# A change to a kernel

A Trainium2 kernel in raw Bass. Each change is traced through the code before it is run; then its result is given, and at the end why.

## The inputs

From the reference program:

~~~python
kernel_name = 'mk_sandwich_d1_jaxref_r8_6673c6'
_drawn_inputs = setup_inputs
def setup_inputs(seed: int=0):
    np.random.seed(seed)
    _w = jnp.asarray
    def _L0_attn_setup():
        import jax, jax.numpy as jnp
        import numpy as np
        N_FILTERS = 128
        N_HEADS = 16
        key = jax.random.key(seed)
        k1, k2, k3 = jax.random.split(key, 3)
        x = jax.random.normal(k1, (8, 128, N_FILTERS), dtype=jnp.float32)
        w_qkv = jax.random.normal(k2, (N_FILTERS, N_FILTERS * 3), dtype=jnp.float32) * (0.02 / N_FILTERS) ** 0.5
        w_out = jax.random.normal(k3, (N_FILTERS, N_FILTERS), dtype=jnp.float32) * (0.02 / N_FILTERS) ** 0.5
        return {'x': x, 'w_qkv': w_qkv, 'w_out': w_out}
    _L0_attn_in = _L0_attn_setup()
    def _L0_ffn_setup():
        import jax, jax.numpy as jnp
        import numpy as np
        B, S, D = (2, 128, 128)
        E, K, F, FS = (8, 2, 64, 128)
        key = jax.random.key(seed)
        ks = jax.random.split(key, 9)
        s = lambda k, shape, fan: jax.random.normal(k, shape, jnp.float32) * fan ** (-0.5)
        return {'x': jax.random.normal(ks[0], (B, S, D), jnp.float32), 'Wr': s(ks[1], (D, E), D), 'Wg': s(ks[2], (E, D, F), D), 'Wu': s(ks[3], (E, D, F), D), 'Wd': s(ks[4], (E, F, D), F), 'Sg': s(ks[5], (D, FS), D), 'Su': s(ks[6], (D, FS), D), 'Sd': s(ks[7], (FS, D), FS), 'expert_bias': jnp.zeros((E,), jnp.float32)}
    _L0_ffn_in = _L0_ffn_setup()
    _d = {'L0_attn_x': _L0_attn_in['x'], 'L0_attn_w_qkv': _L0_attn_in['w_qkv'], 'L0_attn_w_out': _L0_attn_in['w_out'], 'L0_ffn_Wr': _L0_ffn_in['Wr'], 'L0_ffn_Wg': _L0_ffn_in['Wg'], 'L0_ffn_Wu': _L0_ffn_in['Wu'], 'L0_ffn_Wd': _L0_ffn_in['Wd'], 'L0_ffn_Sg': _L0_ffn_in['Sg'], 'L0_ffn_Su': _L0_ffn_in['Su'], 'L0_ffn_Sd': _L0_ffn_in['Sd'], 'L0_ffn_expert_bias': _L0_ffn_in['expert_bias']}
    _x0 = _d['L0_attn_x']
    _d['L0_attn_x'] = jax.random.normal(jax.random.fold_in(jax.random.key(seed), 1), (16, 256, 128), dtype=_x0.dtype)
    del _x0
    return _d
def setup_inputs(seed=0):
    import zlib
    import numpy as np
    out = dict(_drawn_inputs(seed))
    spreads = {'L0_ffn_expert_bias': (0.0, 0.1)}
    factors = {}
    for name, (base, spread) in spreads.items():
        noise = np.random.default_rng([zlib.crc32(name.encode()), seed]).standard_normal(out[name].shape)
        drawn = base * np.exp(spread * noise) if base else spread * noise
        out[name] = jnp.asarray(drawn.astype(out[name].dtype))
    for name, factor in factors.items():
        out[name] = (out[name] * factor).astype(out[name].dtype)
    return out
~~~

## The kernel

This version passes the check below. Parts that the changes do not touch are left out, as marked.

~~~python
from contextlib import ExitStack
import concourse.bass as bass
from concourse import mybir
F32 = mybir.dt.float32
BF16 = mybir.dt.bfloat16
U32 = mybir.dt.uint32
ALU = mybir.AluOpType
ACT = mybir.ActivationFunctionType
AX = mybir.AxisListType
P = 128
EPS = 1e-5
SLOTS = 16
RING = 3
DMA = 16
PARTS_Q = [(0, 3), (0, 2), (0, 1)]
PARTS_K = [(0, 3), (1, 2), (2, 1)]
ROWS = 48
# ... lines 18 to 44 stand in the diff
    NB, N, D = x.shape
    E, _, F = Wg.shape
    H = 16
    DH = D // H
    TT = N // P
    SCALE = float(D) ** -0.5
    STEPS = NB + LAST_LAG
    LOOP_FROM = LAST_LAG + 1
    LOOP_TO = LOOP_FROM + RING * ((NB - LOOP_FROM) // RING)
    assert D == P and N == 256 and 2 * F == P and E == 8 and H * DH == D and NB >= LOOP_TO
    with ExitStack() as ctx:
        def sb(name, shape, dt=F32):
            return ctx.enter_context(nc.sbuf_tensor(name, shape, dt))
        def psum(name, shape):
            return ctx.enter_context(nc.psum_tensor(name, shape, F32))
        def sem(name):
            return ctx.enter_context(nc.semaphore(name))
        wqkv_sb = sb("wqkv_sb", [P, 3 * D])
        wqk_sb = sb("wqk_sb", [P, 2, P])
        wout_sb = sb("wout_sb", [P, D])
        wr_sb = sb("wr_sb", [P, E])
        wg_sb = sb("wg_sb", [P, CHUNKS, P])
        wu_sb = sb("wu_sb", [P, CHUNKS, P])
        wd_sb = sb("wd_sb", [P, CHUNKS, D])
        bias_sb = sb("bias_sb", [P, TT, E])
        ident = sb("ident", [P, P])
        iota_i = sb("iota_i", [P, E], mybir.dt.int32)
        iota = sb("iota", [P, E])
        mhalf = sb("mhalf", [P, TT])
# ... lines 74 to 86 stand in the diff
        pv_sb = sb("pv_sb", [P, 2, N])
        oc = sb("oc", [P, N])
        den = sb("den", [P, N])
        rden = sb("rden", [P, N])
        on = sb("on", [P, N])
        st = {L: sb(f"st{L}", [P, TT, 6]) for L in (1, 2, 3, 4)}
        mv = {L: sb(f"mv{L}", [P, TT, 2]) for L in (1, 2, 3, 4)}
# ... lines 94 to 103 stand in the diff
        top_v = sb("top_v", [P, TT, 8])
        top_i = sb("top_i", [P, TT, 8], U32)
# ... lines 106 to 114 left out
        th = sb("th", [P, 2, N])
# ... lines 116 to 118 left out
        s1p = [psum(f"s1p{n}", [P, TT, N]) for n in range(2)]
        s2p = [psum(f"s2p{n}", [P, TT, N]) for n in range(2)]
        pvp = psum("pvp", [P, 512])
        bank_a = psum("bank_a", [P, 512])
        bank_d = [psum(f"bank_d{n}", [P, 512]) for n in range(2)]
        qk_dram = [nc.dram_tensor(f"qk_dram{r}", [6, 2, DH, 8, N], BF16).ap() for r in range(RING)]
        max_dram = nc.dram_tensor("max_dram", [3, H, N], BF16).ap()
        pv_dram = nc.dram_tensor("pv_dram", [2, P, N], F32).ap()
        rw_dram = nc.dram_tensor("rw_dram", [E, N], F32).ap()
        wqkv_load = sem("wqkv_load")
        w_load = sem("w_load")
# ... lines 130 to 132 left out
        qk_stacked = sem("qk_stacked")
        max_spilled = sem("max_spilled")
        max_stacked = sem("max_stacked")
        pv_spilled = sem("pv_spilled")
        pv_loaded = sem("pv_loaded")
        rw_spilled = sem("rw_spilled")
        rw_loaded = sem("rw_loaded")
# ... lines 140 to 148 left out
        xT_copied = sem("xT_copied")
        qk_done = sem("qk_done")
        part1_done = sem("part1_done")
        rest1_done = sem("rest1_done")
# ... lines 153 to 155 left out
        v_copied = sem("v_copied")
        s1_done = sem("s1_done")
        max_done = sem("max_done")
        maxT_done = sem("maxT_done")
        max1_done = sem("max1_done")
        max_rest_done = sem("max_rest_done")
# ... lines 162 to 165 left out
        pv_done = sem("pv_done")
        pv_copied = sem("pv_copied")
# ... lines 168 to 173 stand in the diff
        router_done = sem("router_done")
        logits_done = sem("logits_done")
# ... lines 176 to 186 left out
        wT_copied = sem("wT_copied")
        gu_done = sem("gu_done")
        tanh_done = sem("tanh_done")
        ha_done = sem("ha_done")
# ... lines 191 to 196 stand in the diff
        vareps_done = {L: sem(f"vareps{L}_done") for L in (1, 2, 3, 4)}
        rstd_done = {L: sem(f"rstd{L}_done") for L in (1, 2, 3, 4)}
        applied = {L: sem(f"applied{L}") for L in (1, 2, 3, 4)}
        block = ctx.enter_context(nc.Block())
        def count(per, b, k=0):
            if isinstance(b, int):
                return per * min(b, NB) + (k if b < NB else 0) if b >= 0 else 0
            return b * per + k if per != 1 else b + k
        def some(n):
            return not isinstance(n, int) or n > 0
        def steps(eng, slots):
            for i in range(LOOP_FROM):
                slots(i, i % RING)
            with eng.Fori(LOOP_FROM, LOOP_TO - RING + 1, RING) as i:
                for r in range(RING):
                    slots(i + r if r else i, (LOOP_FROM + r) % RING)
            for i in range(LOOP_TO, STEPS):
                slots(i, i % RING)
        def live(b):
            return not isinstance(b, int) or 0 <= b < NB
        def due(i, s, name):
            lag, slot = WHEN[name]
# ... lines 219 to 224 stand in the diff
            def load_weights():
                sp.dma_start(wr_sb[:], Wr).then_inc(w_load, DMA)
                sp.dma_start(wg_sb[:, 4, :], Sg).then_inc(w_load, DMA)
                sp.dma_start(wu_sb[:, 4, :], Su).then_inc(w_load, DMA)
                sp.dma_start(wd_sb[:, 4, :], Sd).then_inc(w_load, DMA)
                for e2 in range(2):
                    es = slice(4 * e2, 4 * e2 + 4)
                    half = slice(F * e2, F * e2 + F)
                    sp.dma_start(wg_sb[:, 0:4, half], Wg[es].rearrange("c d f -> d c f")).then_inc(w_load, DMA)
                    sp.dma_start(wu_sb[:, 0:4, half], Wu[es].rearrange("c d f -> d c f")).then_inc(w_load, DMA)
                    sp.dma_start(wd_sb[half, 0:4, :], Wd[es].rearrange("c f d -> f c d")).then_inc(w_load, DMA)
                for t in range(TT):
                    sp.dma_start(bias_sb[:, t, :], bias.rearrange("(a e) -> a e", a=1).broadcast_to([P, E])).then_inc(w_load, DMA)
                for gj in range(8):
                    for u in range(2):
                        sp.dma_start(wout_sb[16 * gj + 8 * u:16 * gj + 8 * u + 8, :],
                                     w_out[64 * u + 8 * gj:64 * u + 8 * gj + 8, :]).then_inc(w_load, DMA)
            def slots(i, r):
                for s in range(SLOTS):
                    if due(i, s, "load_x"):
                        b = i
                        if some(n_wait := count(TT, b)):
                            sp.wait_ge(applied[1], n_wait)
                        sp.dma_start(x_sb[:], x[b].rearrange("(t p) d -> p t d", p=P)).then_inc(x_load, DMA)
# ... lines 249 to 259 stand in the diff
                        for u in range(2):
# ... lines 261 to 274 stand in the diff
                        b = i - lag("max_stack")
                        sp.wait_ge(max_spilled, count(DMA, b, DMA))
                        q = qs[(r - lag("max_stack")) % RING]
                        for u in range(2):
                            sp.dma_start(q[64 * u + ROWS:64 * u + ROWS_MAX], max_dram[:, 8 * u:8 * u + 8, :]).then_inc(max_stacked, DMA)
# ... lines 280 to 289 stand in the diff
                        sp.dma_start(den[:], rows[:, 16:32, :]).then_inc(pv_loaded, DMA)
                    if due(i, s, "load_x2"):
                        b = i - lag("load_x2")
                        if some(n_wait := count(1, b)):
                            sp.wait_ge(add2_done, n_wait)
# ... lines 295 to 304 stand in the diff
                            sp.dma_start(rwb[F * e2:F * e2 + F].rearrange("p c n -> p (c n)"), src).then_inc(rw_loaded, DMA)
                    if due(i, s, "store"):
                        b = i - lag("store")
                        sp.wait_ge(add4_done, count(1, b, 1))
                        sp.dma_start(out[b].rearrange("(t p) d -> p t d", p=P), x4[:]).then_inc(stored, DMA)
            steps(sp, slots)
            sp.wait_ge(stored, DMA * NB)
        @block.tensor
        def _(pe):
            pe.wait_ge(consts, 3)
            pe.wait_ge(wqk_done, 2)
            def s1(b, r, k):
                h = head_of(k)
                row = 64 * (h // 8)
                if k == 0:
                    pe.wait_ge(qk_stacked, count(12 * DMA, b, 12 * DMA))
                    pe.wait_ge(ones_done, 1) if isinstance(b, int) and b == 0 else None
                if some(n_wait := count(H, b, k - 1)):
                    pe.wait_ge(max_done, n_wait)
                for c in range(TT):
                    mm = pe.matmul(s1p[k % 2][:, c, :], qs[r][row:row + ROWS, h % 8, c * P:(c + 1) * P],
                                   ks[r][row:row + ROWS, h % 8, :], start=True, stop=True)
                mm.then_inc(s1_done, 1)
            def s2(b, r, k):
                h = head_of(k)
                row = 64 * (h // 8)
                if k == 0:
                    pe.wait_ge(max_stacked, count(2 * DMA, b, 2 * DMA))
                if some(n_wait := count(H, b, k - 1)):
                    pe.wait_ge(exp_done, n_wait)
                for c in range(TT):
                    mm = pe.matmul(s2p[k % 2][:, c, :], ks[r][row:row + ROWS_MAX, h % 8, c * P:(c + 1) * P],
                                   qs[r][row:row + ROWS_MAX, h % 8, :], start=True, stop=True)
                mm.then_inc(s2_done, 1)
            def pv(b, r, g, n):
                u, c = n // TT, n % TT
                if n == 0:
                    pe.wait_ge(exp_done, count(H, b, 8 * g + 8))
                    pe.wait_ge(v_copied, count(1, b, 1))
                    if some(n_wait := count(2, b, g)):
                        pe.wait_ge(pv_copied, n_wait)
                for j in range(4):
                    k = 8 * g + 2 * j + u
                    mm = pe.matmul(pvp[32 * j:32 * j + 32, 0:N], va[r][:, c, k, :], pr[:, k, c * N:(c + 1) * N],
                                   start=(n == 0), stop=(n == 3))
                if n == 3:
                    mm.then_inc(pv_done, 1)
            def slots(i, r):
                for s in range(SLOTS):
                    if due(i, s, "maxT"):
# ... lines 355 to 395 stand in the diff
                    if due(i, s, "proj"):
                        b = i - lag("proj")
# ... lines 398 to 405 stand in the diff
                        mm.then_inc(proj_done, 1)
# ... lines 407 to 413 stand in the diff
                        mm.then_inc(x3T_done, 1)
# ... lines 415 to 422 stand in the diff
                        mm.then_inc(router_done, 1)
                    for n in range(CHUNKS):
                        if due(i, s, f"gu{n}"):
                            b = i - lag(f"gu{n}")
# ... lines 427 to 444 stand in the diff
                    if due(i, s, "down"):
# ... lines 446 to 452 stand in the diff
                                mm = pe.matmul(bank_d[0][:, c * P:(c + 1) * P], src, wd_sb[:, n, :],
                                               start=(n == 0), stop=(n == CHUNKS - 1))
                        mm.then_inc(down_done, 1)
            steps(pe, slots)
        @block.scalar
# ... lines 458 to 466 stand in the diff
                        nc.scalar.activation(pr[:, k, :], s2p[k % 2][:].rearrange("p c n -> p (c n)"),
                                             ACT.Exp, scale=SCALE).then_inc(exp_done, 1)
                    if due(i, s, "max1"):
                        b = i - lag("max1")
# ... lines 471 to 473 left out
                        nc.scalar.activation(mparts[:, 0, :], bank_a[0:H, 0:N], ACT.Copy, scale=-1.0).then_inc(max1_done, 1)
                    if due(i, s, "max2"):
                        b = i - lag("max2")
                        act.wait_ge(max_rest_done, count(1, b, 1))
                        if some(n_wait := count(DMA, b)):
                            act.wait_ge(max_spilled, n_wait)
# ... lines 480 to 488 stand in the diff
                            act.wait_ge(qk_spilled, n_wait)
                        nc.scalar.copy(parts[:, 0:2, :].rearrange("p a n -> p (a n)"), bank_a[:]).then_inc(part1_done, 1)
                    if due(i, s, "part2"):
# ... lines 492 to 502 stand in the diff
                        cp.then_inc(v_copied, 1)
                    for g in range(2):
                        if due(i, s, f"pv_copy{g}"):
                            b = i - lag(f"pv_copy{g}")
                            act.wait_ge(pv_done, count(2, b, g + 1))
# ... lines 508 to 513 stand in the diff
                        if some(n_wait := count(CHUNKS, b)):
                            act.wait_ge(gu_done, n_wait)
                        nc.scalar.copy(x3T[:], bank_d[1][:, 0:N]).then_inc(x3T_copied, 1)
                    for n in range(CHUNKS):
                        if due(i, s, f"tanh{n}"):
                            b = i - lag(f"tanh{n}")
# ... lines 520 to 526 stand in the diff
                        if some(n_wait := count(1, b)):
                            act.wait_ge(gp2_done, n_wait)
                        nc.scalar.activation(ge[:], gd[:], ACT.Exp).then_inc(gexp_done, 1)
                    if due(i, s, "wT_copy"):
                        b = i - lag("wT_copy")
# ... lines 532 to 534 left out
                        nc.scalar.copy(rwT[:], bank_a[0:E, 0:N]).then_inc(wT_copied, 1)
            steps(act, slots)
        @block.vector
        def _(dve):
            for r in range(RING):
# ... lines 540 to 542 left out
            for r in range(RING):
                nc.vector.memset(va[r][:], 0.0).then_inc(zeroed, 1)
            dve.wait_ge(zeroed, RING)
            for r in range(RING):
                dst = va[r][:].rearrange("p c (x u) k -> p (c x) (u k)", u=2)
# ... lines 548 to 551 left out
            for n in range(2):
                nc.vector.tensor_copy(wqk_sb[:, n, :].rearrange("p (u d x) -> p u d x", u=2, d=DH),
                                      wqkv_sb[:, n * D:(n + 1) * D].rearrange("p (u x d) -> p u d x", u=2, x=8)).then_inc(wqk_done, 1)
            dve.wait_ge(iota_i_done, 1)
            nc.vector.tensor_copy(iota[:], iota_i[:]).then_inc(consts, 1)
            def stats(L, b, tiles):
                if some(n_wait := count(TT, b)):
                    dve.wait_ge(aggr_done[L], n_wait)
                for t in range(TT):
                    nc.vector.bn_stats(st[L][:, t, :], tiles(t)).then_inc(stats_done[L], 1)
            def apply(L, b, dst, tiles):
                dve.wait_ge(rstd_done[L], count(1, b, 1))
# ... lines 564 to 571 stand in the diff
                        b = i - lag("max_rest")
# ... lines 573 to 575 left out
                        nc.vector.scalar_tensor_tensor(out=mrest[:], in0=bank_a[0:H, 0:N], scalar=-1.0, in1=mparts[:, 0, :],
                                                       op0=ALU.mult, op1=ALU.subtract).then_inc(max_rest_done, 1)
                    for L in (1, 2, 3, 4):
                        if due(i, s, f"aggr{L}"):
                            b = i - lag(f"aggr{L}")
# ... lines 581 to 593 stand in the diff
                                nc.vector.bn_aggr(mv[L][:, t, :], st[L][:, t, :]).then_inc(aggr_done[L], 1)
                    if due(i, s, "stats1"):
                        dve.wait_ge(x_load, count(DMA, i, DMA))
                        stats(1, i, lambda t: x_sb[:, t, :])
                    if due(i, s, "apply1"):
                        if some(n_wait := count(1, i)):
                            dve.wait_ge(xT_done, n_wait)
                        apply(1, i, xn, lambda t: x_sb[:, t, :])
                    if due(i, s, "rest1"):
# ... lines 603 to 606 left out
                        nc.vector.tensor_tensor(rest[:], bank_a[:], parts[:, 0:2, :].rearrange("p a n -> p (a n)"),
                                                ALU.subtract).then_inc(rest1_done, 1)
                    if due(i, s, "recip"):
                        b = i - lag("recip")
                        dve.wait_ge(pv_loaded, count(2 * DMA, b, 2 * DMA))
                        if some(n_wait := count(1, b)):
                            dve.wait_ge(norm_done, n_wait)
# ... lines 614 to 626 stand in the diff
                        dve.wait_ge(add2_done, count(1, b, 1))
                        stats(3, b, lambda t: x2b[:, t, :])
                    if due(i, s, "apply3"):
                        b = i - lag("apply3")
                        x2b = x2[(r - lag("apply3")) % RING]
                        if some(n_wait := count(1, b)):
                            dve.wait_ge(x3T_done, n_wait)
                        apply(3, b, x3, lambda t: x2b[:, t, :])
                    if due(i, s, "top"):
                        b = i - lag("top")
# ... lines 637 to 639 left out
                        nc.vector.tensor_tensor(lg[:].rearrange("p t e -> p (t e)"), bank_d[0][:, 0:TT * E],
                                                bias_sb[:].rearrange("p t e -> p (t e)"), ALU.add).then_inc(logits_done, 1)
                        dve.wait_ge(consts, 3)
                        dve.wait_ge(logits_done, count(1, b, 1))
# ... lines 644 to 679 left out
                                                        ALU.is_equal, ALU.mult).then_inc(wa_done, 1)
# ... lines 681 to 687 stand in the diff
                            nc.vector.scalar_tensor_tensor(out=ha[:, n % 2, :], in0=th[:, n % 2, :], scalar=1.0, in1=bank[:, 0:N],
                                                           op0=ALU.add, op1=ALU.mult).then_inc(ha_done, 1)
                            dve.wait_ge(ha_done, count(CHUNKS, b, n + 1))
                            if some(n_wait := count(1, b)):
                                dve.wait_ge(down_done, n_wait)
                            nc.vector.scalar_tensor_tensor(out=hb[:, ORDER[n], :], in0=ha[:, n % 2, :], scalar=0.5, in1=bank[:, N:2 * N],
# ... lines 694 to 706 stand in the diff
            nc.gpsimd.memset(ident[:], 0.0).then_inc(ident_zeroed, 1)
            pool.wait_ge(ident_zeroed, 1)
            nc.gpsimd.affine_select(out=ident[:], in_=ident[:], compare_op=ALU.not_equal, fill=1.0, base=0,
# ... lines 710 to 712 left out
            def rstd(L, b):
# ... lines 714 to 718 left out
                if some(n_wait := count(TT, b)):
                    pool.wait_ge(applied[L], n_wait)
# ... lines 721 to 723 left out
            def slots(i, r):
                for s in range(SLOTS):
# ... lines 726 to 741 left out
                    if due(i, s, "norm"):
                        b = i - lag("norm")
                        pool.wait_ge(recip_done, count(1, b, 1))
                        if some(n_wait := count(1, b)):
                            pool.wait_ge(proj_done, n_wait)
                        nc.gpsimd.tensor_tensor(on[:], oc[:], rden[:], ALU.mult).then_inc(norm_done, 1)
                    if due(i, s, "add2"):
                        b = i - lag("add2")
                        pool.wait_ge(applied[2], count(TT, b, TT))
# ... lines 751 to 753 left out
                        nc.gpsimd.tensor_tensor(flat(x2[(r - lag("add2")) % RING]), flat(y2), flat(x_res), ALU.add).then_inc(add2_done, 1)
# ... lines 755 to 761 left out
                    for n in range(4):
                        if due(i, s, f"hw{n}"):
                            b = i - lag(f"hw{n}")
                            if n == 0:
                                pool.wait_ge(rw_loaded, count(2 * DMA, b, 2 * DMA))
# ... lines 767 to 775 left out
                        nc.gpsimd.tensor_tensor(flat(x4), flat(y4), flat(x2[(r - lag("add4")) % RING]), ALU.add).then_inc(add4_done, 1)
# ... lines 777 to 795 left out
~~~

## The check

Each version is built for the chip and then run in the instruction-level simulator with its race detector on. The run must end, and the outputs must be finite and agree with the reference within bounds. A version can fail by a data race, a semaphore race, a deadlock, NaN or inf, wrong values, a read of memory that it has not written, or a refusal by the build. The simulator fills memory that was never written with NaN and refuses most reads of bytes that still belong to an earlier tile.

## Change 1, to the kernel above

~~~diff
--- before.py
+++ after.py
@@ -18,27 +18,27 @@
 ROWS_MAX = 51
 CHUNKS = 5
 ORDER = [4, 0, 1, 2, 3]
-LAST_LAG = 5
-WHEN = {
-    "load_x": (0, 0), "stats1": (0, 2), "aggr1": (0, 3), "rstd1": (0, 2), "apply1": (0, 3), "xT": (0, 4),
-    "xT_copy": (0, 4), "qk": (0, 5), "part1": (0, 5), "rest1": (0, 6), "part2": (0, 7),
-    "part3": (0, 7), "spill": (0, 8), "stack": (0, 10), "v": (0, 13), "v_copy": (0, 14),
-    "maxT": (2, 1), "max1": (2, 1), "max_rest": (2, 2), "max2": (2, 2), "max3": (2, 3),
-    "max_spill": (2, 4), "max_stack": (2, 6),
-    "pv_copy0": (3, 5), "pv_copy1": (3, 13), "pv_spill0": (3, 6), "pv_spill1": (3, 14),
-    "pv_load": (4, 0), "recip": (4, 2), "norm": (4, 3), "proj": (4, 4), "load_x2": (4, 1),
-    "stats2": (4, 5), "aggr2": (4, 6), "rstd2": (4, 5), "apply2": (4, 6), "add2": (4, 6),
-    "stats3": (4, 7), "aggr3": (4, 8), "rstd3": (4, 7), "apply3": (4, 8), "x3T": (4, 9), "x3T_copy": (4, 9),
-    "router": (4, 11), "top": (4, 11), "gate_exp": (4, 12), "gates": (4, 13), "weights": (4, 13),
-    "wT": (4, 15), "wT_copy": (5, 0), "w_spill": (5, 0), "w_load": (5, 2),
-    "gu0": (4, 10), "gu1": (4, 12), "gu2": (4, 13), "gu3": (4, 14), "gu4": (4, 15),
-    "tanh0": (4, 10), "tanh1": (4, 12), "tanh2": (4, 13), "tanh3": (4, 14), "tanh4": (4, 15),
-    "h0": (4, 11), "h1": (4, 13), "h2": (4, 14), "h3": (4, 15), "h4": (5, 0),
-    "hw0": (5, 3), "hw1": (5, 3), "hw2": (5, 4), "hw3": (5, 4), "down": (5, 7),
-    "stats4": (5, 8), "aggr4": (5, 9), "rstd4": (5, 8), "apply4": (5, 9), "add4": (5, 9), "store": (5, 10),
+AT = {
+    "load_x": 0, "stats1": 2, "aggr1": 3, "rstd1": 3, "apply1": 5, "xT": 6, "xT_copy": 6,
+    "qk": 7, "part1": 8, "rest1": 9, "part2": 10, "part3": 11, "spill": 12, "stack": 20,
+    "v": 26, "v_copy": 27,
+    "s1": 27, "maxT": 44, "max1": 44, "max_rest": 45, "max2": 46, "max3": 47,
+    "max_spill": 48, "max_stack": 50,
+    "s2": 53, "pv0": 61, "pv_copy0": 65, "pv_spill0": 66, "pv1": 69, "pv_copy1": 73,
+    "pv_spill1": 74, "pv_load": 76, "recip": 78, "load_x2": 79, "norm": 80,
+    "proj": 82, "proj_copy": 83, "stats2": 84, "aggr2": 85, "rstd2": 85, "apply2": 87, "add2": 87,
+    "stats3": 89, "aggr3": 90, "rstd3": 90, "apply3": 92, "x3T": 93, "x3T_copy": 94,
+    "router": 95, "top": 96, "gate_exp": 97, "gates": 98, "weights": 99, "wT": 100, "wT_copy": 101,
+    "w_spill": 102, "w_load": 104,
+    "gu0": 95, "gu1": 98, "gu2": 100, "gu3": 101, "gu4": 103,
+    "tanh0": 96, "tanh1": 99, "tanh2": 101, "tanh3": 102, "tanh4": 104,
+    "h0": 97, "h1": 100, "h2": 102, "h3": 103, "h4": 105,
+    "hw0": 106, "hw1": 106, "hw2": 107, "hw3": 107, "down": 109, "down_copy": 110,
+    "stats4": 111, "aggr4": 112, "rstd4": 112, "apply4": 114, "add4": 115, "store": 116,
 }
-S2_SLOT = 8
-PV_WHEN = [[(3, 1), (3, 2), (3, 3), (3, 4)], [(3, 9), (3, 10), (3, 11), (3, 12)]]
+WHEN = {name: divmod(at, SLOTS) for name, at in AT.items()}
+LAST_LAG = max(AT.values()) // SLOTS
+BANK = [1, 1, 0, 1, 0]
 def head_of(k):
     return 8 * (k % 2) + k // 2
 def sandwich(nc, x, w_qkv, w_out, Wr, Wg, Wu, Wd, Sg, Su, Sd, bias, out):
@@ -74,13 +74,13 @@
         eps = sb("eps", [P, TT])
         x_sb = sb("x_sb", [P, TT, D])
         xn = sb("xn", [P, TT, D])
-        xT = sb("xT", [P, N])
+        xT = [sb(f"xT{r}", [P, N]) for r in range(RING)]
         parts = sb("parts", [P, 6, N], BF16)
         rest = sb("rest", [P, 2 * N])
         qs = [sb(f"qs{r}", [P, 8, N], BF16) for r in range(RING)]
         ks = [sb(f"ks{r}", [P, 8, N], BF16) for r in range(RING)]
         va = [sb(f"va{r}", [P, TT, H, 32]) for r in range(RING)]
-        mx = sb("mx", [P, TT, H])
+        mx = [sb(f"mx{r}", [P, TT, H]) for r in range(RING)]
         mparts = sb("mparts", [H, 3, N], BF16)
         mrest = sb("mrest", [H, N])
         pr = sb("pr", [P, H, 2 * N])
@@ -94,10 +94,12 @@
         vareps = {L: sb(f"vareps{L}", [P, TT]) for L in (1, 2, 3, 4)}
         rs = {L: sb(f"rs{L}", [P, TT]) for L in (1, 2, 3, 4)}
         x_res = sb("x_res", [P, TT, D])
+        proj = sb("proj", [P, TT, D])
         y2 = sb("y2", [P, TT, D])
         x2 = [sb(f"x2_{r}", [P, TT, D]) for r in range(RING)]
         x3 = sb("x3", [P, TT, D])
         x3T = sb("x3T", [P, N])
+        down = sb("down", [P, TT, D])
         y4 = sb("y4", [P, TT, D])
         x4 = sb("x4", [P, TT, D])
         lg = sb("lg", [P, TT, E])
@@ -168,6 +170,7 @@
         recip_done = sem("recip_done")
         norm_done = sem("norm_done")
         proj_done = sem("proj_done")
+        proj_copied = sem("proj_copied")
         add2_done = sem("add2_done")
         x3T_done = sem("x3T_done")
         x3T_copied = sem("x3T_copied")
@@ -191,6 +194,7 @@
         h_done = sem("h_done")
         hw_done = sem("hw_done")
         down_done = sem("down_done")
+        down_copied = sem("down_copied")
         add4_done = sem("add4_done")
         stats_done = {L: sem(f"stats{L}_done") for L in (1, 2, 3, 4)}
         aggr_done = {L: sem(f"aggr{L}_done") for L in (1, 2, 3, 4)}
@@ -219,6 +223,11 @@
             return slot == s and live(i - lag)
         def lag(name):
             return WHEN[name][0]
+        def turn(i, s, name, count):
+            for n in range(count):
+                l, slot = divmod(AT[name] + n, SLOTS)
+                if slot == s and live(i - l):
+                    yield l, n
         @block.sync
         def _(sp):
             sp.dma_start(wqkv_sb[:], w_qkv).then_inc(wqkv_load, DMA)
@@ -249,11 +258,14 @@
                         if isinstance(i, int) and i == 0:
                             load_weights()
                     if due(i, s, "spill"):
-                        b = i
+                        b = i - lag("spill")
                         sp.wait_ge(part3_done, count(1, b, 1))
                         sp.dma_start(qk_dram[r].rearrange("a u d x n -> (u d x) a n"), parts[:]).then_inc(qk_spilled, DMA)
                     if due(i, s, "stack"):
-                        b = i
+                        b = i - lag("stack")
+                        rb = (r - lag("stack")) % RING
+                        if isinstance(b, int) and live(b - 1):
+                            sp.wait_ge(s1_done, count(H, b - 1, 1))
                         if some(n_wait := count(H, b - 2)):
                             sp.wait_ge(s2_done, n_wait)
                         sp.wait_ge(qk_spilled, count(DMA, b, DMA))
@@ -261,14 +273,16 @@
                             row = 64 * u
                             for n in range(3):
                                 first, copies = PARTS_Q[n]
-                                src = qk_dram[r][2 * first:2 * (first + copies):2, u].rearrange("a d x n -> a d (x n)")
-                                sp.dma_start(qs[r][row:row + 8 * copies], src).then_inc(qk_stacked, DMA)
+                                src = qk_dram[rb][2 * first:2 * (first + copies):2, u].rearrange("a d x n -> a d (x n)")
+                                sp.dma_start(qs[rb][row:row + 8 * copies], src).then_inc(qk_stacked, DMA)
                                 first, copies = PARTS_K[n]
-                                src = qk_dram[r][2 * first + 1:2 * first + 2, u].rearrange("a d x n -> a d (x n)").broadcast_to([copies, DH, 8 * N])
-                                sp.dma_start(ks[r][row:row + 8 * copies], src).then_inc(qk_stacked, DMA)
+                                src = qk_dram[rb][2 * first + 1:2 * first + 2, u].rearrange("a d x n -> a d (x n)").broadcast_to([copies, DH, 8 * N])
+                                sp.dma_start(ks[rb][row:row + 8 * copies], src).then_inc(qk_stacked, DMA)
                                 row += 8 * copies
                     if due(i, s, "max_spill"):
                         b = i - lag("max_spill")
+                        if isinstance(b, int) and b > 0:
+                            sp.wait_ge(max_stacked, count(2 * DMA, b))
                         sp.wait_ge(max3_done, count(1, b, 1))
                         sp.dma_start(max_dram.rearrange("a h n -> h a n"), mparts[:]).then_inc(max_spilled, DMA)
                     if due(i, s, "max_stack"):
@@ -280,10 +294,14 @@
                     for g in range(2):
                         if due(i, s, f"pv_spill{g}"):
                             b = i - lag(f"pv_spill{g}")
+                            if isinstance(b, int) and b > 0:
+                                sp.wait_ge(pv_loaded, count(2 * DMA, b))
                             sp.wait_ge(pv_copied, count(2, b, g + 1))
                             sp.dma_start(pv_dram[g], pv_sb[:, g, :]).then_inc(pv_spilled, DMA)
                     if due(i, s, "pv_load"):
                         b = i - lag("pv_load")
+                        if isinstance(b, int) and b > 0:
+                            sp.wait_ge(norm_done, count(1, b))
                         sp.wait_ge(pv_spilled, count(2 * DMA, b, 2 * DMA))
                         rows = pv_dram.rearrange("g (j k) n -> (g j) k n", k=32)
                         sp.dma_start(oc[:], rows[:, 0:16, :]).then_inc(pv_loaded, DMA)
@@ -295,10 +313,14 @@
                         sp.dma_start(x_res[:], x[b].rearrange("(t p) d -> p t d", p=P)).then_inc(x_res_load, DMA)
                     if due(i, s, "w_spill"):
                         b = i - lag("w_spill")
+                        if isinstance(b, int) and b > 0:
+                            sp.wait_ge(rw_loaded, count(2 * DMA, b))
                         sp.wait_ge(wT_copied, count(1, b, 1))
                         sp.dma_start(rw_dram, rwT[:]).then_inc(rw_spilled, DMA)
                     if due(i, s, "w_load"):
                         b = i - lag("w_load")
+                        if isinstance(b, int) and b > 0:
+                            sp.wait_ge(hw_done, count(4, b))
                         sp.wait_ge(rw_spilled, count(DMA, b, DMA))
                         for e2 in range(2):
                             src = rw_dram[4 * e2:4 * e2 + 4].rearrange("(a c) n -> a (c n)", a=1).broadcast_to([F, 4 * N])
@@ -355,41 +377,45 @@
                         b = i - lag("maxT")
                         pe.wait_ge(max_done, count(H, b, H))
                         pe.wait_ge(v_copied, count(1, b + 1, 1))
-                        if some(n_wait := count(1, b - 3, 1)):
-                            pe.wait_ge(wT_copied, n_wait)
+                        if not live(b + 1) and live(b - 4):
+                            pe.wait_ge(wT_copied, count(1, b - 4, 1))
                         for c in range(TT):
-                            mm = pe.transpose(bank_a[0:H, c * P:(c + 1) * P], mx[:, c, :], ident[:])
+                            mm = pe.transpose(bank_a[0:H, c * P:(c + 1) * P], mx[(r - lag("maxT")) % RING][:, c, :], ident[:])
                         mm.then_inc(maxT_done, 1)
-                    if live(i - 1):
-                        s1(i - 1, (r - 1) % RING, s)
-                    b = i - 2 if s >= S2_SLOT else i - 3
-                    if live(b):
-                        s2(b, (r - (2 if s >= S2_SLOT else 3)) % RING, (s - S2_SLOT) % SLOTS)
+                    for l, k in turn(i, s, "s1", H):
+                        s1(i - l, (r - l) % RING, k)
+                    for l, k in turn(i, s, "s2", H):
+                        s2(i - l, (r - l) % RING, k)
                     for g in range(2):
-                        for n in range(4):
-                            l, slot = PV_WHEN[g][n]
-                            if slot == s and live(i - l):
-                                pv(i - l, (r - l) % RING, g, n)
+                        for l, n in turn(i, s, f"pv{g}", 4):
+                            pv(i - l, (r - l) % RING, g, n)
                     if due(i, s, "xT"):
                         b = i
                         pe.wait_ge(applied[1], count(TT, b, TT))
-                        if some(n_wait := count(1, b - 2, 1)):
-                            pe.wait_ge(max_rest_done, n_wait)
-                        if not live(b - 2):
-                            if some(n_wait := count(1, b - 1, 1)):
-                                pe.wait_ge(v_copied, n_wait)
+                        if live(b - 6):
+                            pe.wait_ge(wT_copied, count(1, b - 6, 1))
+                        elif live(b - 3):
+                            pe.wait_ge(max_rest_done, count(1, b - 3, 1))
+                        elif live(b - 2):
+                            pe.wait_ge(v_copied, count(1, b - 2, 1))
+                        elif live(b - 1):
+                            pe.wait_ge(rest1_done, count(1, b - 1, 1))
                         for c in range(TT):
                             mm = pe.transpose(bank_a[:, c * P:(c + 1) * P], xn[:, c, :], ident[:])
                         mm.then_inc(xT_done, 1)
                     if due(i, s, "qk"):
                         pe.wait_ge(xT_copied, count(1, i, 1))
                         for n in range(2):
-                            mm = pe.matmul(bank_a[:, n * N:(n + 1) * N], wqk_sb[:, n, :], xT[:], start=True, stop=True)
+                            mm = pe.matmul(bank_a[:, n * N:(n + 1) * N], wqk_sb[:, n, :], xT[r][:], start=True, stop=True)
                         mm.then_inc(qk_done, 1)
                     if due(i, s, "v"):
-                        pe.wait_ge(rest1_done, count(1, i, 1))
+                        b = i - lag("v")
+                        x_T = xT[(r - lag("v")) % RING]
+                        pe.wait_ge(rest1_done, count(1, b + 1, 1))
+                        if not live(b + 1) and live(b - 5):
+                            pe.wait_ge(wT_copied, count(1, b - 5, 1))
                         for c in range(TT):
-                            mm = pe.matmul(bank_a[:, c * P:(c + 1) * P], xT[:, c * P:(c + 1) * P],
+                            mm = pe.matmul(bank_a[:, c * P:(c + 1) * P], x_T[:, c * P:(c + 1) * P],
                                            wqkv_sb[:, 2 * D:3 * D].rearrange("p (u x d) -> p x u d", u=2, x=8),
                                            start=True, stop=True)
                         mm.then_inc(v_done, 1)
@@ -398,8 +424,8 @@
                         if isinstance(b, int) and b == 0:
                             pe.wait_ge(w_load, DMA * 28)
                         pe.wait_ge(norm_done, count(1, b, 1))
-                        if some(n_wait := count(CHUNKS, b - 1, 4)):
-                            pe.wait_ge(h_done, n_wait)
+                        if some(n_wait := count(1, b)):
+                            pe.wait_ge(logits_done, n_wait)
                         for c in range(TT):
                             mm = pe.matmul(bank_d[0][:, c * P:(c + 1) * P], on[:, c * P:(c + 1) * P], wout_sb[:],
                                            start=True, stop=True)
@@ -407,7 +433,7 @@
                     if due(i, s, "x3T"):
                         b = i - lag("x3T")
                         pe.wait_ge(applied[3], count(TT, b, TT))
-                        if some(n_wait := count(CHUNKS, b)):
+                        if some(n_wait := count(CHUNKS, b - 1, 4)):
                             pe.wait_ge(h_done, n_wait)
                         for c in range(TT):
                             mm = pe.transpose(bank_d[1][:, c * P:(c + 1) * P], x3[:, c, :], ident[:])
@@ -415,8 +441,8 @@
                     if due(i, s, "router"):
                         b = i - lag("router")
                         pe.wait_ge(x3T_copied, count(1, b, 1))
-                        if some(n_wait := count(TT, b)):
-                            pe.wait_ge(applied[4], n_wait)
+                        if some(n_wait := count(1, b)):
+                            pe.wait_ge(down_copied, n_wait)
                         for c in range(TT):
                             mm = pe.matmul(bank_d[0][:, c * E:(c + 1) * E], x3T[:, c * P:(c + 1) * P], wr_sb[:],
                                            start=True, stop=True)
@@ -427,18 +453,19 @@
                             c = ORDER[n]
                             if n == 0:
                                 pe.wait_ge(x3T_copied, count(1, b, 1))
-                            elif n == 1:
-                                pe.wait_ge(logits_done, count(1, b, 1))
+                            elif n == 2:
+                                pe.wait_ge(proj_copied, count(1, b + 1, 1))
+                                if not live(b + 1):
+                                    pe.wait_ge(logits_done, count(1, b, 1))
                             else:
-                                if some(n_wait := count(CHUNKS, b, n - 1)):
-                                    pe.wait_ge(h_done, n_wait)
-                            bank = bank_d[(n + 1) % 2]
+                                pe.wait_ge(h_done, count(CHUNKS, b, {1: 1, 3: 2, 4: 3}[n]))
+                            bank = bank_d[BANK[n]]
                             pe.matmul(bank[:, 0:N], wg_sb[:, c, :], x3T[:], start=True, stop=True)
                             pe.matmul(bank[:, N:2 * N], wu_sb[:, c, :], x3T[:], start=True, stop=True).then_inc(gu_done, 1)
                     if due(i, s, "wT"):
                         b = i - lag("wT")
                         pe.wait_ge(rw_done, count(1, b, 1))
-                        pe.wait_ge(v_copied, count(1, b + 4, 1))
+                        pe.wait_ge(max_rest_done, count(1, b + 3, 1))
                         for c in range(TT):
                             mm = pe.transpose(bank_a[0:E, c * P:(c + 1) * P], rw[:, c, :], ident[:])
                         mm.then_inc(wT_done, 1)
@@ -446,7 +473,6 @@
                         b = i - lag("down")
                         pe.wait_ge(hw_done, count(4, b, 4))
                         pe.wait_ge(h_done, count(CHUNKS, b, CHUNKS))
-                        pe.wait_ge(applied[2], count(TT, b + 1, TT))
                         for c in range(TT):
                             for n in range(CHUNKS):
                                 src = hw[:, n, c * P:(c + 1) * P] if n < 4 else hb[:, 4, c * P:(c + 1) * P]
@@ -458,9 +484,8 @@
         def _(act):
             def slots(i, r):
                 for s in range(SLOTS):
-                    b = i - 2 if s >= S2_SLOT else i - 3
-                    if live(b):
-                        k = (s - S2_SLOT) % SLOTS
+                    for l, k in turn(i, s, "s2", H):
+                        b = i - l
                         act.wait_ge(s2_done, count(H, b, k + 1))
                         if some(n_wait := count(2, b - 1, k // 8 + 1)):
                             act.wait_ge(pv_done, n_wait)
@@ -480,9 +505,9 @@
                         nc.scalar.copy(mparts[:, 1, :], mrest[:]).then_inc(max2_done, 1)
                     if due(i, s, "xT_copy"):
                         act.wait_ge(xT_done, count(1, i, 1))
-                        if some(n_wait := count(1, i)):
+                        if some(n_wait := count(1, i - 2)):
                             act.wait_ge(v_done, n_wait)
-                        nc.scalar.copy(xT[:], bank_a[:, 0:N]).then_inc(xT_copied, 1)
+                        nc.scalar.copy(xT[r][:], bank_a[:, 0:N]).then_inc(xT_copied, 1)
                     if due(i, s, "part1"):
                         act.wait_ge(qk_done, count(1, i, 1))
                         if some(n_wait := count(DMA, i)):
@@ -492,11 +517,11 @@
                         act.wait_ge(rest1_done, count(1, i, 1))
                         nc.scalar.copy(parts[:, 2:4, :].rearrange("p a n -> p (a n)"), rest[:]).then_inc(part2_done, 1)
                     if due(i, s, "v_copy"):
-                        b = i
+                        b = i - lag("v_copy")
                         act.wait_ge(v_done, count(1, b, 1))
                         if some(n_wait := count(2, b - 2)):
                             act.wait_ge(pv_done, n_wait)
-                        dst = va[r][:].rearrange("p c (x u) k -> p (c x) (u k)", u=2)
+                        dst = va[(r - lag("v_copy")) % RING][:].rearrange("p c (x u) k -> p (c x) (u k)", u=2)
                         for u in range(2):
                             cp = nc.scalar.copy(dst[:, :, 40 * u:40 * u + DH],
                                                 bank_a[:, 0:N].rearrange("p (x u d) -> p x u d", u=2, d=DH)[:, :, u, :])
@@ -508,6 +533,18 @@
                             if some(n_wait := count(2 * DMA, b - 1, DMA * (g + 1))):
                                 act.wait_ge(pv_spilled, n_wait)
                             nc.scalar.copy(pv_sb[:, g, :], pvp[:, 0:N]).then_inc(pv_copied, 1)
+                    if due(i, s, "proj_copy"):
+                        b = i - lag("proj_copy")
+                        act.wait_ge(proj_done, count(1, b, 1))
+                        if some(n_wait := count(TT, b)):
+                            act.wait_ge(applied[2], n_wait)
+                        nc.scalar.copy(proj[:].rearrange("p t d -> p (t d)"), bank_d[0][:, 0:N]).then_inc(proj_copied, 1)
+                    if due(i, s, "down_copy"):
+                        b = i - lag("down_copy")
+                        act.wait_ge(down_done, count(1, b, 1))
+                        if some(n_wait := count(TT, b)):
+                            act.wait_ge(applied[4], n_wait)
+                        nc.scalar.copy(down[:].rearrange("p t d -> p (t d)"), bank_d[0][:, 0:N]).then_inc(down_copied, 1)
                     if due(i, s, "x3T_copy"):
                         b = i - lag("x3T_copy")
                         act.wait_ge(x3T_done, count(1, b, 1))
@@ -520,7 +557,7 @@
                             act.wait_ge(gu_done, count(CHUNKS, b, n + 1))
                             if some(n_wait := count(CHUNKS, b, n - 1)):
                                 act.wait_ge(ha_done, n_wait)
-                            nc.scalar.activation(th[:, n % 2, :], bank_d[(n + 1) % 2][:, 0:N], ACT.Tanh, scale=0.5).then_inc(tanh_done, 1)
+                            nc.scalar.activation(th[:, n % 2, :], bank_d[BANK[n]][:, 0:N], ACT.Tanh, scale=0.5).then_inc(tanh_done, 1)
                     if due(i, s, "gate_exp"):
                         b = i - lag("gate_exp")
                         act.wait_ge(gd_done, count(1, b, 1))
@@ -564,8 +601,6 @@
                 for t in range(TT):
                     nc.vector.tensor_scalar(dst[:, t, :], tiles(t), mv[L][:, t, 0:1], rs[L][:, t:t + 1],
                                             ALU.subtract, ALU.mult).then_inc(applied[L], 1)
-            def half(bank):
-                return lambda t: bank[:, t * P:(t + 1) * P]
             def slots(i, r):
                 for s in range(SLOTS):
                     if due(i, s, "max_rest"):
@@ -581,13 +616,13 @@
                             dve.wait_ge(stats_done[L], count(TT, b, TT))
                             if some(n_wait := count(TT, b)):
                                 dve.wait_ge(applied[L], n_wait)
-                    if live(i - 1):
-                        b = i - 1
-                        dve.wait_ge(s1_done, count(H, b, s + 1))
-                        if s == 0:
-                            if some(n_wait := count(1, b)):
+                    for l, k in turn(i, s, "s1", H):
+                        b = i - l
+                        dve.wait_ge(s1_done, count(H, b, k + 1))
+                        if k == 0:
+                            if some(n_wait := count(1, b - 2)):
                                 dve.wait_ge(maxT_done, n_wait)
-                        nc.vector.tensor_reduce(mx[:, :, head_of(s)], s1p[s % 2][:], AX.X, ALU.max).then_inc(max_done, 1)
+                        nc.vector.tensor_reduce(mx[(r - l) % RING][:, :, head_of(k)], s1p[k % 2][:], AX.X, ALU.max).then_inc(max_done, 1)
                     for L in (1, 2, 3, 4):
                         if due(i, s, f"aggr{L}"):
                             for t in range(TT):
@@ -614,13 +649,13 @@
                         nc.vector.reciprocal(rden[:], den[:]).then_inc(recip_done, 1)
                     if due(i, s, "stats2"):
                         b = i - lag("stats2")
-                        dve.wait_ge(proj_done, count(1, b, 1))
-                        stats(2, b, half(bank_d[0]))
+                        dve.wait_ge(proj_copied, count(1, b, 1))
+                        stats(2, b, lambda t: proj[:, t, :])
                     if due(i, s, "apply2"):
                         b = i - lag("apply2")
                         if some(n_wait := count(1, b)):
                             dve.wait_ge(add2_done, n_wait)
-                        apply(2, b, y2, half(bank_d[0]))
+                        apply(2, b, y2, lambda t: proj[:, t, :])
                     if due(i, s, "stats3"):
                         b = i - lag("stats3")
                         x2b = x2[(r - lag("stats3")) % RING]
@@ -681,7 +716,7 @@
                     for n in range(CHUNKS):
                         if due(i, s, f"h{n}"):
                             b = i - lag(f"h{n}")
-                            bank = bank_d[(n + 1) % 2]
+                            bank = bank_d[BANK[n]]
                             dve.wait_ge(tanh_done, count(CHUNKS, b, n + 1))
                             if some(n_wait := count(CHUNKS, b, n - 1)):
                                 dve.wait_ge(h_done, n_wait)
@@ -694,13 +729,13 @@
                                                            op0=ALU.mult, op1=ALU.mult).then_inc(h_done, 1)
                     if due(i, s, "stats4"):
                         b = i - lag("stats4")
-                        dve.wait_ge(down_done, count(1, b, 1))
-                        stats(4, b, half(bank_d[0]))
+                        dve.wait_ge(down_copied, count(1, b, 1))
+                        stats(4, b, lambda t: down[:, t, :])
                     if due(i, s, "apply4"):
                         b = i - lag("apply4")
                         if some(n_wait := count(1, b)):
                             dve.wait_ge(add4_done, n_wait)
-                        apply(4, b, y4, half(bank_d[0]))
+                        apply(4, b, y4, lambda t: down[:, t, :])
             steps(dve, slots)
         @block.gpsimd
         def _(pool):
~~~

### Trace

1. Diff, hunk by hunk.
 - `AT` replaces `WHEN`. `LAST_LAG` = 116//16 = 7. `BANK` maps the gate/up chunks to `bank_d`.
 - `xT` and `mx` become rings of 3. `proj` and `down` are new SBUF tiles, with `proj_copied` and `down_copied`.
 - `turn` places multi-slot work.
 - SP: `stack` and `spill` get lags. Integer-only waits are added on `s1_done`, `max_stacked`, `pv_loaded`, `norm_done`, `rw_loaded` and `hw_done`.
 - PE: new waits for `bank_a` (maxT, xT, v, wT) and for `bank_d` (proj, x3T, router, gu). `down` drops its `applied[2]` wait.
 - ACT: `turn` for s2, ring indices, and the two new copies out of `bank_d[0]`.
 - DVE: `mx` ring; stats and apply 2/4 read `proj`/`down`.

2. Trips. NB = 16, STEPS = 23, LOOP_FROM = 8, LOOP_TO = 8 + 3·2 = 14. Integer steps are 0–7 and 14–22; the loop covers 8–13. 14 ≤ NB, so every block in the loop is live, and 8 % 3 = 2 keeps the ring phase.

3. `bank_a` at step i: wT(i-6) slot 4, its copy 5, xT(i) 6, qk 7, part1 8, rest1 9, v(i-1) 10, v_copy 11, maxT(i-2) 12, max_rest 13. xT waits `wT_copied` for b-6. For b = 3–5 it takes `max_rest_done` b-3, for b = 2 `v_copied` 0, for b = 1 `rest1_done` 0: each is the previous user. v waits `rest1_done` b+1, and at step 16 also wT_copied(10). maxT waits `v_copied` b+1, and at step 17 wT_copied(11). wT(b) waits `max_rest_done` b+3. At wT(13), step 19, that count is clamped to 16. The earlier reader wT_copy(12) is then ordered by rw_done(13), which needs gate_exp(13), later on the FIFO ACT queue. Closed.

4. `bank_d[0]` in order: down(b-1), copy, router(b), top, proj(b+1), copy, gu2, gu4, down(b). The counts waited for are `down_copied` b, `logits_done` b+1, `proj_copied` b+2, `h_done` 5b+3 (h0–h2), `h_done` 5b+5. Each covers the previous reader. With b+1 dead, gu2 falls back to `logits_done`. `bank_d[1]`: x3T waits 5(b-1)+4, so h3 of b-1 is done; gu1 waits h0; gu3 waits 5b+2, so h1. Closed.

5. Rings. xT_copy(i) waits `v_done` i-2, so v(i-3) has read its slot. The reduce with k = 0 waits `maxT_done` b-2, so maxT(b-3) has read. `v_copy` waits pv_done 2(b-2). `proj` and `down` are overwritten only after `applied[2]`/`applied[4]` of the block before. New operands: ScalarE copies PSUM to SBUF in fp32, which is legal.

6. Do the loop steps need the integer-only waits? `stack(b)`: s2_done 16(b-2) means s2(b-3,15), slot 20, is done, and PE passed s1(b-1,0) at slot 11 earlier. `max_spill`: the max3 chain passes ACT slot 46, after exp(b-1,0) at slot 37, which needed max_stacked(b-1). `pv_load`: proj(b-1) at 66 waits norm, before pv1(b). `w_spill` and `w_load`: down(b-1) at 93 waits hw, before wT(b) at 100. All close.

7. `pv_spill0(b)` in the loop needs recip(b-1), slot 62, to have seen pv_loaded. PE at slot 65 issues s1(b+2,6), which waits `max_done` through k = 4, reduced at slot 63, after recip on DVE. s2(b,12) follows on PE, exp(b,12) waits for it on ACT, and pv_copy0(b) comes after that exp in the same slot. Closed; this chain holds only while block b+2 is live.

8. That chain carries another wait too: pv_copy0(b) has
 `if some(n_wait := count(2 * DMA, b - 1, DMA * (g + 1))): act.wait_ge(pv_spilled, n_wait)`.
 For g = 0 the threshold is 32(b-1)+16, meant for spill0(b-1). Both spills of a block increment `pv_spilled`. Can spill1(b-1) meet it? SP issues spill0(b-1) at 50 and spill1(b-1) at 58. Between them it waits `pv_copied`; pv_copy1(b-1) itself waits only for spills of b-2. Nothing waits for spill0(b-1) to land, so both may be in flight. The Trainium skill's DMA page says two DMAs in flight on one semaphore can satisfy a lower threshold before the first has landed, and that completion is not FIFO per issuing engine. The wait is sound where SP's `pv_load(b-1)`, which waits for 32b, and recip are known to ACT before slot 65. Step 7's chain supplies that for b up to 13: b = 1 at step 5 has s1(3,6) live, and b = 13 at step 17 has s1(15,6) live.

9. b = 14: pv_copy0 at step 18, slot 1, threshold 32·13+16 = 432. spill0(13) is at step 17 slot 2, spill1(13) at slot 10, pv_load(13) at slot 12, recip(13) on DVE at slot 14, norm(13) at step 18 slot 0. s1(16) does not exist; the last reduce is at step 17 slot 10. Is there another path?
 - proj(13) waits `norm_done`, but stands at 82-16 = 66, step 18 slot 2, one slot after the copy.
 - PE at step 17 slot 15 runs router(12) and gu0(12), which wait x3T_copied(12) and down_copied(11); x3T(12) hangs on applied[3](12), slot 12, before recip.
 - ACT: tanh0(12) at slot 0 waits ha_done 59, from step 17 slot 7. max2(15) waits max_rest, slot 13. gate_exp(12) waits on top(12), after recip, but follows pv_copy in the slot body.
 - s2(14,12) waits only `exp_done`.
 No printed wait orders ACT after the 448 mark.

10. So at b = 14 the count runs from 416 towards 448 with spill0(13) and spill1(13) both contributing, and unless another wait shows ACT that spill0(13) has landed, 432 could be met by increments of spill1(13). pv_copy0(14) would then overwrite `pv_sb[:, 0, :]` while spill0(13) may still read it. b = 15 at step 19 is the same case. The old table had proj at (4,4) and pv_copy0 at (3,5): proj(13) preceded s2(14,13) on PE and so that exp on ACT, which closed the same place. The new waits stand on SP: pv_spill0(14) waits pv_loaded(13), but only after the copy.

11. Deadlock, briefly: gu2(b) at 100 waits proj_copy(b+1) at 99, proj at 98, norm at 96, recip at 94; stack at slot 4 waits s2 of the same slot, whose inputs are older. No cycle is seen.

12. Weighing: bank, ring and loop checks close. The open place is the drain, steps 18 and 19, where a half-block threshold on `pv_spilled` loses step 7's cover. Unless another wait covers it, it is a semaphore race in the order graph, with a data race on `pv_sb` behind it; the semaphore is met first. In time, spill0 very probably lands long before, so values would be right, and the doubt is whether the detector judges two DMAs of one queue as unordered. The forecast is a semaphore race.

Verdict before the run: it fails with a semaphore race (chance of passing: 36 in 100).

### Result

The version passed the check.

## Why change 1 passed

A near version failed with a data race:

~~~text
RaceCondition: Single-core race (core 0)
WRITE(pv_dram) without proper synchronization with prior op READ(pv_dram) that updates pv_loaded to 464, but this WRITE only waited on pv_loaded >= 448. Both are SDMA packets (numbered per (queue, engine) ring, over the whole run, in the order their producers registered them): prior is packets on HWDGE queue of SP (qSPDynamicHW) engines 0,1,2,3,4,5,6,7 (#424 on engine 0); current is packets on HWDGE queue of SP (qSPDynamicHW) engines 0,1,2,3,4,5,6,7,8,9,10,11,12,13,14,15 (#427 on engine 0): the two DMAs spray these bytes over their engines differently (or the simulator does not know which engi [cut]
[cut]
~~~

From that version to this one:

~~~diff
--- before.py
+++ after.py
@@ -282,4 +282,6 @@
                     if due(i, s, "max_spill"):
                         b = i - lag("max_spill")
+                        if isinstance(b, int) and b > 0:
+                            sp.wait_ge(max_stacked, count(2 * DMA, b))
                         sp.wait_ge(max3_done, count(1, b, 1))
                         sp.dma_start(max_dram.rearrange("a h n -> h a n"), mparts[:]).then_inc(max_spilled, DMA)
@@ -293,8 +295,12 @@
                         if due(i, s, f"pv_spill{g}"):
                             b = i - lag(f"pv_spill{g}")
+                            if isinstance(b, int) and b > 0:
+                                sp.wait_ge(pv_loaded, count(2 * DMA, b))
                             sp.wait_ge(pv_copied, count(2, b, g + 1))
                             sp.dma_start(pv_dram[g], pv_sb[:, g, :]).then_inc(pv_spilled, DMA)
                     if due(i, s, "pv_load"):
                         b = i - lag("pv_load")
+                        if isinstance(b, int) and b > 0:
+                            sp.wait_ge(norm_done, count(1, b))
                         sp.wait_ge(pv_spilled, count(2 * DMA, b, 2 * DMA))
                         rows = pv_dram.rearrange("g (j k) n -> (g j) k n", k=32)
@@ -308,8 +314,12 @@
                     if due(i, s, "w_spill"):
                         b = i - lag("w_spill")
+                        if isinstance(b, int) and b > 0:
+                            sp.wait_ge(rw_loaded, count(2 * DMA, b))
                         sp.wait_ge(wT_copied, count(1, b, 1))
                         sp.dma_start(rw_dram, rwT[:]).then_inc(rw_spilled, DMA)
                     if due(i, s, "w_load"):
                         b = i - lag("w_load")
+                        if isinstance(b, int) and b > 0:
+                            sp.wait_ge(hw_done, count(4, b))
                         sp.wait_ge(rw_spilled, count(DMA, b, DMA))
                         for e2 in range(2):
~~~

The tightest place is `pv_dram` in the drain. `pv_load` reads it and the next block's `pv_spill0` overwrites it, both as SP DMAs. The DMA page says two DMAs are not ordered by sharing a queue; the message adds that the read used engines 0–7 and the write 0–15.

The message's 464 is 32·14 + 16, the first load of block 14; 448 covers blocks 0–13. The writer is therefore a spill of block 15, likely `pv_spill0` at step 19, slot 2.

While block b+2 exists, its `s1` waits on `max_done` put recip(b-1), which waits for `pv_loaded`, ahead of pv_copy0(b). s1(17) does not exist, and proj(14), which waits `norm_done`, comes one slot after pv_copy0(15). In the printed lines the same chain is already missing at b = 14, since s1(16) does not exist and proj(13) comes one slot after pv_copy0(14); why the run named block 15 first is not shown.

The added line `sp.wait_ge(pv_loaded, count(2 * DMA, b))` demands 480 at b = 15, which is both loads of block 14. It is emitted only at integer steps. The loop, steps 8–13, spills blocks 4–9, where block b+2 is live. The rule, that a reuse whose DMA sprays differently from the reader's must be ordered after the read's completion, comes from the message. Whether the other four added waits are needed alone was not run.

The trace in hindsight. Step 12's forecast went wrong; the waits listed in step 9 agree with the printed code. It took `act.wait_ge(pv_spilled, n_wait)`, with 432 at b = 14 and 464 at b = 15, to be a race the checker would report. Whether the detector lets increments of spill1 meet a threshold meant for spill0 was assumed; step 12 admitted the doubt. The two `sp.dma_start(pv_dram[g], pv_sb[:, g, :])` calls have one shape on one queue, unlike the pair in the message, which sprayed differently. The DMA page gives no guarantee of issue order for an intermediate count; the passing version still has that wait.

Step 7 found the cover of `pv_spill0`, and step 10 saw the new SP wait, but treated it as an aside instead of recognising it as the repair of the lost chain. Step 9 called b = 14 unordered; the near run complained first about block 14's load, so that claim is not confirmed.

To carry over. When a schedule is shifted, recheck in the drain each DRAM scratch reuse that leaned on a later block's work, and look for an explicit wait on the reader's full count. Before forecasting a race on a partial-count DMA wait, look for another wait that shows the waiting engine that the earlier DMA has landed.
